# First version of a single-core fused kernel: pre-layernorm, user/item embedding, the two products with the adjacency matrix, output layernorm and residual, synchronised by hand over five engines

A Trainium2 kernel in raw Bass, reviewed for correctness before it was run.

## The reference

~~~python
import numpy as np
import jax
import jax.numpy as jnp
def _softmax(x, axis=-1):
    return jax.nn.softmax(x, axis=axis)
def _gelu(x):
    return jax.nn.gelu(x, approximate=True)
def _silu(x):
    return jax.nn.silu(x)
def _sigmoid(x):
    return jax.nn.sigmoid(x)
def _layernorm(x, axis=-1, eps=1e-05):
    m = jnp.mean(x, axis=axis, keepdims=True)
    v = jnp.var(x, axis=axis, keepdims=True)
    return (x - m) / jnp.sqrt(v + eps)
def _scatter_add(tgt, idx, src, axis=0):
    return tgt.at[idx].add(src)
def _segment_sum(src, seg, n):
    return jax.ops.segment_sum(src, seg, n)
kernel_name = 'mk_adj_preln_d1_adj_r2_351932'
def setup_inputs(seed: int=0):
    np.random.seed(seed)
    _w = jnp.asarray
    def _rec_inputs():
        import jax
        import jax.numpy as jnp
        _gk = jax.random.key(seed)
        x = 0.0001732 + 1 * jax.random.normal(jax.random.fold_in(_gk, 1), (5120, 64), jnp.float32)
        _w = (1.0 + jnp.arange(5120, dtype=jnp.float32)) ** (-0.5)
        _w = _w / _w.mean()
        _pij = jnp.clip(0.00078125 * _w[:, None] * _w[None, :], 0.0, 1.0)
        _a = jax.random.uniform(jax.random.fold_in(_gk, 2), (5120, 5120)) < _pij
        _af = _a.astype(jnp.float32)
        _af = _af * jax.random.uniform(jax.random.fold_in(_gk, 3), (5120, 5120), jnp.float32, 0.05, 0.02)
        adj = _af
        return (x, adj)
    x, adj = _rec_inputs()
    def _L0_gnn_setup():
        import jax, jax.numpy as jnp
        import numpy as np
        N_USERS = 2048
        N_ITEMS = 3072
        EMB = 64
        LN_EPS = 1e-05
        key = jax.random.key(seed)
        ks = jax.random.split(key, 10)
        N = N_USERS + N_ITEMS
        ego = jax.random.normal(ks[0], (N, EMB), jnp.float32)
        adj = (jax.random.uniform(ks[1], (N, N), jnp.float32) < 0.01).astype(jnp.float32) * 0.02
        xav = float(np.sqrt(6.0 / (EMB + EMB)))
        W_u = jax.random.uniform(ks[2], (EMB, EMB), jnp.float32, -xav, xav)
        W_i = jax.random.uniform(ks[3], (EMB, EMB), jnp.float32, -xav, xav)
        diag_u = jax.random.uniform(ks[4], (N_USERS,), jnp.float32, 0.99, 1.01)
        diag_i = jax.random.uniform(ks[5], (N_ITEMS,), jnp.float32, 0.99, 1.01)
        par_u = jax.random.uniform(ks[6], (2,), jnp.float32, 0.0, 0.99)
        par_i = jax.random.uniform(ks[7], (2,), jnp.float32, 0.0, 0.99)
        ln_gamma = jnp.ones((EMB,), jnp.float32)
        ln_beta = jnp.zeros((EMB,), jnp.float32)
        return {'ego_embeddings': ego, 'adj': adj, 'W_u': W_u, 'diag_u': diag_u, 'par_u': par_u, 'W_i': W_i, 'diag_i': diag_i, 'par_i': par_i, 'ln_gamma': ln_gamma, 'ln_beta': ln_beta}
    _L0_gnn_all = _L0_gnn_setup()
    _L0_gnn_in = {k: v for k, v in _L0_gnn_all.items() if k in ('W_u', 'diag_u', 'par_u', 'W_i', 'diag_i', 'par_i', 'ln_gamma', 'ln_beta')}
    del _L0_gnn_all
    return {'x': x, 'adj': adj, 'L0_gnn_W_u': _L0_gnn_in['W_u'], 'L0_gnn_diag_u': _L0_gnn_in['diag_u'], 'L0_gnn_par_u': _L0_gnn_in['par_u'], 'L0_gnn_W_i': _L0_gnn_in['W_i'], 'L0_gnn_diag_i': _L0_gnn_in['diag_i'], 'L0_gnn_par_i': _L0_gnn_in['par_i'], 'L0_gnn_ln_gamma': _L0_gnn_in['ln_gamma'], 'L0_gnn_ln_beta': _L0_gnn_in['ln_beta']}
def reference(x, adj, L0_gnn_W_u, L0_gnn_diag_u, L0_gnn_par_u, L0_gnn_W_i, L0_gnn_diag_i, L0_gnn_par_i, L0_gnn_ln_gamma, L0_gnn_ln_beta):
    import jax
    import jax.numpy as jnp
    def _L0_gnn_ref(ego_embeddings, adj, W_u, diag_u, par_u, W_i, diag_i, par_i, ln_gamma, ln_beta):
        import jax, jax.numpy as jnp
        import numpy as np
        N_USERS = 2048
        N_ITEMS = 3072
        EMB = 64
        LN_EPS = 1e-05
        nu = diag_u.shape[0]
        res = ego_embeddings
        ego_u = ego_embeddings[:nu]
        ego_i = ego_embeddings[nu:]
        u = par_u[0] * par_u[1] * (diag_u[:, None] * ego_u @ W_u) + ego_u
        i = par_i[0] * par_i[1] * (diag_i[:, None] * ego_i @ W_i) + ego_i
        e = jnp.concatenate([u, i], axis=0)
        h = adj @ (adj.T @ e)
        mu = jnp.mean(h, axis=-1, keepdims=True)
        var = jnp.var(h, axis=-1, keepdims=True)
        out = (h - mu) * jax.lax.rsqrt(var + LN_EPS) * ln_gamma + ln_beta + res
        return out
    h = jnp.maximum(_layernorm(x, axis=-1), 0.0)
    x = x + _L0_gnn_ref(h, adj, L0_gnn_W_u, L0_gnn_diag_u, L0_gnn_par_u, L0_gnn_W_i, L0_gnn_diag_i, L0_gnn_par_i, L0_gnn_ln_gamma, L0_gnn_ln_beta)
    return x
_drawn_inputs = setup_inputs
def setup_inputs(seed=0):
    import zlib
    import numpy as np
    out = dict(_drawn_inputs(seed))
    spreads = {'L0_gnn_ln_gamma': (1.0, 0.2), 'L0_gnn_ln_beta': (0.0, 0.1)}
    factors = {'L0_gnn_diag_u': 8.0, 'L0_gnn_W_i': 2.924, 'L0_gnn_diag_i': 8.0}
    for name, (base, spread) in spreads.items():
        noise = np.random.default_rng([zlib.crc32(name.encode()), seed]).standard_normal(out[name].shape)
        drawn = base * np.exp(spread * noise) if base else spread * noise
        out[name] = jnp.asarray(drawn.astype(out[name].dtype))
    for name, factor in factors.items():
        out[name] = (out[name] * factor).astype(out[name].dtype)
    return out
~~~

## The kernel

A first version; none has passed the check yet.

The kernel computes relu(layernorm(x)), the diagonally scaled per-type linear map, h = adj @ (adj.T @ e), and the closing layernorm with both residuals in one pass over ten 512-column panels of adj. Each panel is loaded by rows for the first product. For the second product, half of its rows are transposed in place by TensorE and the other half come from a host-transposed copy. The first product of panel g runs beside the second product of panel g-1, and h stays in five PSUM banks throughout. Every buffer hand-over is a counted semaphore, with rolled loops over the panel pairs.

~~~python
from contextlib import ExitStack
import concourse.bass as bass
from concourse import mybir
P = 128
N = 5120
D = 64
N_USERS = 2048
CHUNK = 512
PANELS = N // CHUNK
BLOCKS = CHUNK // P
GROUPS = N // (2 * CHUNK)
GT = 2 * BLOCKS
TILES = N // P
USER_GROUPS = N_USERS // (2 * CHUNK)
LN_EPS = 1e-5
F32 = mybir.dt.float32
ALU = mybir.AluOpType
ACT = mybir.ActivationFunctionType
AX = mybir.AxisListType
def gnn_layer(nc, x, adj_rows, adj_cols, w_u, w_i, diag, par_u, par_i, gamma, beta, out):
    ctx = ExitStack()
    with ctx:
        def sb(name, shape):
            return ctx.enter_context(nc.sbuf_tensor(name, shape, F32))
        def sem(name):
            return ctx.enter_context(nc.semaphore(name))
        turned = sb("turned", [P, 2, GROUPS, BLOCKS, CHUNK])
        direct = sb("direct", [P, GROUPS, BLOCKS, CHUNK])
        cols = sb("cols", [P, GROUPS, BLOCKS, CHUNK])
        xs = sb("xs", [P, TILES, D])
        e = sb("e", [P, TILES, D])
        ident = sb("ident", [P, P])
        wdiag = sb("wdiag", [P, 2, P])
        diag_s = sb("diag_s", [P, TILES])
        par = sb("par", [P, 2, 2])
        gamma_s = sb("gamma_s", [P, D])
        beta_s = sb("beta_s", [P, D])
        eps = sb("eps", [P, 1])
        centred = sb("centred", [P, 2, GT, D])
        squares = sb("squares", [P, 2, GT, D])
        scaled = sb("scaled", [P, 2, GT, D])
        mean = sb("mean", [P, 2, GT])
        var = sb("var", [P, 2, GT])
        rstd = sb("rstd", [P, 2, GT])
        across = sb("across", [P, 2, CHUNK])
        t_across = sb("t_across", [P, CHUNK])
        t = sb("t", [P, 2, BLOCKS, D])
        h_acc = ctx.enter_context(nc.psum_tensor("h_acc", [P, GROUPS, CHUNK], F32))
        t_acc = ctx.enter_context(nc.psum_tensor("t_acc", [P, CHUNK], F32))
        turn = ctx.enter_context(nc.psum_tensor("turn", [P, 2, CHUNK], F32))
        s_x = [sem(f"s_x{m}") for m in range(GROUPS)]
        s_diag = sem("s_diag")
        s_vectors = sem("s_vectors")
        s_w = sem("s_w")
        s_turned = [[sem(f"s_turned{a}{m}") for m in range(GROUPS)] for a in range(2)]
        s_direct = [sem(f"s_direct{m}") for m in range(GROUPS)]
        s_cols = [sem(f"s_cols{m}") for m in range(GROUPS)]
        s_eps = sem("s_eps")
        s_zero = sem("s_zero")
        s_ident = sem("s_ident")
        s_sum = sem("s_sum")
        s_mean = sem("s_mean")
        s_centred = sem("s_centred")
        s_squares = sem("s_squares")
        s_var = sem("s_var")
        s_std = sem("s_std")
        s_rstd = sem("s_rstd")
        s_scale = sem("s_scale")
        s_h = sem("s_h")
        s_h_across = sem("s_h_across")
        s_h_copied = sem("s_h_copied")
        s_hw = sem("s_hw")
        s_hw_copied = sem("s_hw_copied")
        s_hw_back = sem("s_hw_back")
        s_dhw = sem("s_dhw")
        s_e = sem("s_e")
        s_res = sem("s_res")
        s_res_part = sem("s_res_part")
        s_first_done = sem("s_first_done")
        s_second_done = sem("s_second_done")
        s_turn_full = [sem(f"s_turn_full{b}") for b in range(2)]
        s_turn_kept = [sem(f"s_turn_kept{b}") for b in range(2)]
        s_t_across = sem("s_t_across")
        s_t_back = sem("s_t_back")
        s_t = sem("s_t")
        s_o_across = sem("s_o_across")
        s_o_back = sem("s_o_back")
        s_o_gamma = sem("s_o_gamma")
        s_o_scaled = sem("s_o_scaled")
        s_o_done = sem("s_o_done")
        s_out = sem("s_out")
        TURNS = GROUPS * BLOCKS // 2
        def steps(eng, step):
            step(0, 0, 0)
            step(1, 1, 0)
            with eng.Fori(0, PANELS // 2 - 1) as i:
                step(2 * i + 2, 0, i + 1)
                step(2 * i + 3, 1, i + 1)
            step(PANELS, 0, PANELS // 2)
        def has_first(g):
            return not (isinstance(g, int) and g == PANELS)
        def has_second(g):
            return not (isinstance(g, int) and g == 0)
        def wait_count(eng, s, count):
            if not (isinstance(count, int) and count <= 0):
                eng.wait_ge(s, count)
        block = ctx.enter_context(nc.Block())
        @block.sync
        def _(sp):
            sp.dma_start(xs[:, 0:GT, :], x[:, 0:GT, :]).then_inc(s_x[0], 16)
            sp.dma_start(diag_s[:], diag).then_inc(s_diag, 16)
            for n, v in enumerate((par_u, par_i)):
                sp.dma_start(par[:, n, :], v.partition_broadcast(P)).then_inc(s_diag, 16)
            def step(g, a, half):
                for m in range(GROUPS):
                    if has_first(g):
                        if not isinstance(g, int) or g >= 2:
                            sp.wait_ge(s_second_done, GROUPS * (g - 2) + m + 1)
                        sp.dma_start(turned[:, a, m].rearrange("p b c -> p (b c)"),
                                     adj_rows[g, m, 0]).then_inc(s_turned[a][m], 16)
                        if has_second(g):
                            sp.wait_ge(s_first_done, GROUPS * (g - 1) + m + 1)
                        sp.dma_start(direct[:, m].rearrange("p b c -> p (b c)"),
                                     adj_rows[g, m, 1]).then_inc(s_direct[m], 16)
                    if has_second(g):
                        if not isinstance(g, int) or g >= 2:
                            sp.wait_ge(s_second_done, GROUPS * (g - 2) + m + 1)
                        sp.dma_start(cols[:, m].rearrange("p b c -> p (b c)"),
                                     adj_cols[g - 1, m]).then_inc(s_cols[m], 16)
            steps(sp, step)
            for m in range(GROUPS):
                sp.wait_ge(s_o_done, m + 1)
                sp.dma_start(out[:, GT * m:GT * (m + 1), :], xs[:, GT * m:GT * (m + 1), :]).then_inc(s_out, 16)
            sp.wait_ge(s_out, 16 * GROUPS)
        @block.gpsimd
        def _(pool):
            nc.gpsimd.memset(eps[:], LN_EPS).then_inc(s_eps, 1)
            nc.gpsimd.memset(ident[:], 0.0).then_inc(s_zero, 1)
            nc.gpsimd.memset(wdiag[:], 0.0).then_inc(s_zero, 1)
            pool.wait_ge(s_zero, 1)
            nc.gpsimd.affine_select(out=ident[:], in_=ident[:], compare_op=ALU.not_equal, fill=1.0, base=0,
                                    pattern=[[-1, P]], channel_multiplier=1).then_inc(s_ident, 1)
            pool.wait_ge(s_vectors, 32)
            for m in range(GROUPS):
                tiles = slice(GT * m, GT * (m + 1))
                pool.wait_ge(s_x[m], 16)
                pool.wait_ge(s_centred, m + 1)
                nc.gpsimd.tensor_tensor(xs[:, tiles, :], xs[:, tiles, :],
                                        beta_s[:].unsqueeze(1).to_broadcast([P, GT, D]),
                                        ALU.add).then_inc(s_res_part, 1)
                pool.wait_ge(s_res_part, m + 1)
                pool.wait_ge(s_h, m + 1)
                nc.gpsimd.tensor_tensor(xs[:, tiles, :], xs[:, tiles, :], e[:, tiles, :], ALU.add).then_inc(s_res, 1)
            for m in range(GROUPS):
                n = GROUPS + m
                pool.wait_ge(s_centred, n + 1)
                if m >= 2:
                    pool.wait_ge(s_o_scaled, m - 1)
                nc.gpsimd.tensor_tensor(scaled[:, n % 2], centred[:, n % 2],
                                        gamma_s[:].unsqueeze(1).to_broadcast([P, GT, D]),
                                        ALU.mult).then_inc(s_o_gamma, 1)
        @block.scalar
        def _(act):
            for m in range(1, GROUPS):
                act.dma_start(xs[:, GT * m:GT * (m + 1), :], x[:, GT * m:GT * (m + 1), :]).then_inc(s_x[m], 16)
            act.wait_ge(s_zero, 2)
            for n, w in enumerate((w_u, w_i)):
                for d in range(2):
                    act.dma_start(wdiag[D * d:D * (d + 1), n, D * d:D * (d + 1)], w).then_inc(s_w, 16)
            act.dma_start(gamma_s[:], gamma.partition_broadcast(P)).then_inc(s_vectors, 16)
            act.dma_start(beta_s[:], beta.partition_broadcast(P)).then_inc(s_vectors, 16)
            def square(n):
                act.wait_ge(s_centred, n + 1)
                if n >= 2:
                    act.wait_ge(s_var, n - 1)
                nc.scalar.activation(squares[:, n % 2], centred[:, n % 2], ACT.Square).then_inc(s_squares, 1)
            def std(n):
                act.wait_ge(s_var, n + 1)
                if n == 0:
                    act.wait_ge(s_eps, 1)
                nc.scalar.activation(var[:, n % 2], var[:, n % 2], ACT.Sqrt, bias=eps[:],
                                     scale=1.0 / D).then_inc(s_std, 1)
            def h_across(m):
                act.wait_ge(s_h_across, m + 1)
                if m >= 2:
                    act.wait_ge(s_hw_back, m - 1)
                nc.scalar.copy(across[:, m % 2], h_acc[:, m]).then_inc(s_h_copied, 1)
            def hw_across(m):
                act.wait_ge(s_hw, m + 1)
                nc.scalar.copy(across[:, m % 2], h_acc[:, m]).then_inc(s_hw_copied, 1)
            def step(g, a, half):
                for m in range(GROUPS):
                    if isinstance(g, int) and g == 0 and m + 1 < GROUPS:
                        layer_input(m + 1)
                    if has_first(g):
                        if m == GROUPS - 1:
                            act.wait_ge(s_first_done, GROUPS * (g + 1))
                            nc.scalar.copy(t_across[:], t_acc[:]).then_inc(s_t_across, 1)
                        for b in range(1, BLOCKS, 2):
                            act.wait_ge(s_turn_full[1], TURNS * g + 2 * m + b // 2 + 1)
                            nc.scalar.copy(turned[:, a, m, :, P * b:P * (b + 1)],
                                           turn[:, 1].rearrange("p (k r) -> p k r", k=BLOCKS)
                                           ).then_inc(s_turn_kept[1], 1)
            def layer_input(m):
                square(m)
                std(m)
                h_across(m)
                hw_across(m)
            layer_input(0)
            steps(act, step)
            for m in range(GROUPS):
                act.wait_ge(s_second_done, GROUPS * (PANELS - 1) + m + 1)
                if m >= 2:
                    act.wait_ge(s_o_back, m - 1)
                nc.scalar.copy(across[:, m % 2], h_acc[:, m]).then_inc(s_o_across, 1)
                square(GROUPS + m)
                std(GROUPS + m)
        @block.vector
        def _(dve):
            def normalise(n, source):
                nc.vector.tensor_reduce(mean[:, n % 2], source, AX.X, ALU.add).then_inc(s_sum, 1)
                dve.wait_ge(s_sum, n + 1)
                nc.vector.tensor_scalar(mean[:, n % 2], mean[:, n % 2], 1.0 / D, None, ALU.mult).then_inc(s_mean, 1)
                dve.wait_ge(s_mean, n + 1)
                nc.vector.tensor_tensor(centred[:, n % 2], source,
                                        mean[:, n % 2].unsqueeze(2).to_broadcast([P, GT, D]),
                                        ALU.subtract).then_inc(s_centred, 1)
            def variance(n):
                dve.wait_ge(s_squares, n + 1)
                nc.vector.tensor_reduce(var[:, n % 2], squares[:, n % 2], AX.X, ALU.add).then_inc(s_var, 1)
                dve.wait_ge(s_std, n + 1)
                nc.vector.reciprocal(rstd[:, n % 2], var[:, n % 2]).then_inc(s_rstd, 1)
                dve.wait_ge(s_rstd, n + 1)
                return rstd[:, n % 2].unsqueeze(2).to_broadcast([P, GT, D])
            def layer_input(m):
                dve.wait_ge(s_x[m], 16)
                normalise(m, xs[:, GT * m:GT * (m + 1), :])
                r = variance(m)
                nc.vector.scalar_tensor_tensor(e[:, GT * m:GT * (m + 1), :], centred[:, m % 2], 0.0, r,
                                               ALU.max, ALU.mult).then_inc(s_h, 1)
            def embed(m):
                tiles = slice(GT * m, GT * (m + 1))
                dve.wait_ge(s_hw_back, m + 1)
                nc.vector.tensor_tensor(scaled[:, m % 2], h_acc[:, m].rearrange("p (k d) -> p k d", d=D),
                                        diag_s[:, tiles].unsqueeze(2).to_broadcast([P, GT, D]),
                                        ALU.mult).then_inc(s_dhw, 1)
                dve.wait_ge(s_dhw, m + 1)
                dve.wait_ge(s_res, m + 1)
                nc.vector.tensor_tensor(e[:, tiles, :], scaled[:, m % 2], e[:, tiles, :], ALU.add).then_inc(s_e, 1)
            def keep_turn(g, a, m, b):
                dve.wait_ge(s_turn_full[0], TURNS * g + 2 * m + b // 2 + 1)
                nc.vector.tensor_copy(turned[:, a, m, :, P * b:P * (b + 1)],
                                      turn[:, 0].rearrange("p (k r) -> p k r", k=BLOCKS)
                                      ).then_inc(s_turn_kept[0], 1)
            def step(g, a, half):
                for m in range(GROUPS):
                    if has_first(g):
                        prologue = isinstance(g, int) and g == 0 and m + 1 < GROUPS
                        if prologue:
                            layer_input(m + 1)
                        keep_turn(g, a, m, 0)
                        if prologue:
                            embed(m + 1)
                        if m == GROUPS - 1:
                            dve.wait_ge(s_t_back, g + 1)
                            nc.vector.tensor_reduce(t[:, a],
                                                    t_acc[:].rearrange("p (b s d) -> p b d s", b=BLOCKS, s=2),
                                                    AX.X, ALU.add).then_inc(s_t, 1)
                        keep_turn(g, a, m, 2)
            layer_input(0)
            dve.wait_ge(s_diag, 48)
            for n, (lo, hi) in enumerate(((0, N_USERS // P), (N_USERS // P, TILES))):
                nc.vector.tensor_scalar(diag_s[:, lo:hi], diag_s[:, lo:hi], par[:, n, 0:1], par[:, n, 1:2],
                                        ALU.mult, ALU.mult).then_inc(s_scale, 1)
            dve.wait_ge(s_scale, 2)
            embed(0)
            steps(dve, step)
            for m in range(GROUPS):
                n = GROUPS + m
                dve.wait_ge(s_o_back, m + 1)
                normalise(n, turn[:, m % 2].rearrange("p (k d) -> p k d", d=D))
                r = variance(n)
                dve.wait_ge(s_o_gamma, m + 1)
                nc.vector.tensor_tensor(scaled[:, n % 2], scaled[:, n % 2], r, ALU.mult).then_inc(s_o_scaled, 1)
                dve.wait_ge(s_o_scaled, m + 1)
                dve.wait_ge(s_res, GROUPS)
                res = xs[:, GT * m:GT * (m + 1), :].rearrange("p (s b) d -> p b s d", s=2)
                nc.vector.tensor_tensor(res, scaled[:, n % 2].rearrange("p (b s) d -> p b s d", s=2), res,
                                        ALU.add).then_inc(s_o_done, 1)
        @block.tensor
        def _(pe):
            def h_turn(m):
                if m == 0:
                    pe.wait_ge(s_ident, 1)
                pe.wait_ge(s_h, m + 1)
                for b in range(BLOCKS):
                    last = nc.tensor.transpose(h_acc[:, m, P * b:P * (b + 1)],
                                               e[:, GT * m + 2 * b:GT * m + 2 * b + 2, :]
                                               .rearrange("p k d -> p (k d)"), ident[:])
                last.then_inc(s_h_across, 1)
            def h_weights(m):
                if m == 0:
                    pe.wait_ge(s_w, 64)
                pe.wait_ge(s_h_copied, m + 1)
                nc.tensor.matmul(h_acc[:, m], wdiag[:, int(m >= USER_GROUPS)], across[:, m % 2],
                                 start=True, stop=True).then_inc(s_hw, 1)
            def hw_turn(m):
                pe.wait_ge(s_hw_copied, m + 1)
                for b in range(BLOCKS):
                    last = nc.tensor.transpose(h_acc[:, m, P * b:P * (b + 1)],
                                               across[:, m % 2, P * b:P * (b + 1)], ident[:])
                last.then_inc(s_hw_back, 1)
            def first(g, a, half, m):
                pe.wait_ge(s_turned[a][m], 16 * (half + 1))
                pe.wait_ge(s_direct[m], 16 * (g + 1))
                if isinstance(g, int) and g == 0:
                    pe.wait_ge(s_e, m + 1)
                if m == 0 and has_second(g):
                    pe.wait_ge(s_t, g)
                for k in range(BLOCKS):
                    for s, rows in enumerate((turned[:, a, m, k], direct[:, m, k])):
                        last = nc.tensor.matmul(t_acc[D * s:D * (s + 1), :], e[:, GT * m + BLOCKS * s + k, :], rows,
                                                start=(m == 0 and k == 0),
                                                stop=(m == GROUPS - 1 and k == BLOCKS - 1))
                last.then_inc(s_first_done, 1)
            def turn_block(g, a, m, b):
                wait_count(pe, s_turn_kept[b % 2], TURNS * g + 2 * m + b // 2)
                for k in range(BLOCKS):
                    last = nc.tensor.transpose(turn[:, b % 2, P * k:P * (k + 1)],
                                               turned[:, a, m, k, P * b:P * (b + 1)], ident[:])
                last.then_inc(s_turn_full[b % 2], 1)
            def second(g, a, half, m, blocks):
                if blocks[0] == 0:
                    pe.wait_ge(s_cols[m], 16 * g)
                    for b in range(2):
                        pe.wait_ge(s_turn_kept[b], TURNS * (g - 1) + 2 * m + 2)
                    if m == 0:
                        pe.wait_ge(s_t, g)
                for b in blocks:
                    for s, rows in enumerate((turned[:, 1 - a, m, :, P * b:P * (b + 1)], cols[:, m, b])):
                        last = nc.tensor.matmul(h_acc[D * s:D * (s + 1), m], t[:, 1 - a, b, :], rows,
                                                start=(isinstance(g, int) and g == 1 and b == 0),
                                                stop=(isinstance(g, int) and g == PANELS and b == BLOCKS - 1),
                                                skip_group_check=True)
                if blocks[-1] == BLOCKS - 1:
                    last.then_inc(s_second_done, 1)
            def t_turn(g):
                pe.wait_ge(s_t_across, g + 1)
                for b in range(BLOCKS):
                    last = nc.tensor.transpose(t_acc[:, P * b:P * (b + 1)], t_across[:, P * b:P * (b + 1)], ident[:])
                last.then_inc(s_t_back, 1)
            def step(g, a, half):
                for m in range(GROUPS):
                    prologue = isinstance(g, int) and g == 0 and m + 1 < GROUPS
                    if has_first(g):
                        first(g, a, half, m)
                        if prologue:
                            h_turn(m + 1)
                        turn_block(g, a, m, 0)
                        if prologue:
                            h_weights(m + 1)
                        turn_block(g, a, m, 1)
                        if prologue:
                            hw_turn(m + 1)
                    if has_second(g):
                        second(g, a, half, m, (0, 1))
                    if has_first(g):
                        if m == GROUPS - 1:
                            t_turn(g)
                        turn_block(g, a, m, 2)
                        turn_block(g, a, m, 3)
                    if has_second(g):
                        second(g, a, half, m, (2, 3))
                    if not has_first(g) and m >= 1:
                        out_turn(m - 1)
            def out_turn(m):
                pe.wait_ge(s_o_across, m + 1)
                if m >= 2:
                    pe.wait_ge(s_centred, GROUPS + m - 1)
                else:
                    pe.wait_ge(s_turn_kept[m], TURNS * PANELS)
                for b in range(BLOCKS):
                    last = nc.tensor.transpose(turn[:, m % 2, P * b:P * (b + 1)],
                                               across[:, m % 2, P * b:P * (b + 1)], ident[:])
                last.then_inc(s_o_back, 1)
            h_turn(0)
            h_weights(0)
            hw_turn(0)
            steps(pe, step)
            out_turn(GROUPS - 1)
def kernel(x, adj, L0_gnn_W_u, L0_gnn_diag_u, L0_gnn_par_u, L0_gnn_W_i, L0_gnn_diag_i, L0_gnn_par_i,
           L0_gnn_ln_gamma, L0_gnn_ln_beta):
    import concourse.bacc as bacc
    import numpy as np
    from concourse.bass_utils import run_bass_kernel_spmd
    def tiles(v):
        v = np.asarray(v)
        return np.ascontiguousarray(np.swapaxes(v.reshape(TILES, P, *v.shape[1:]), 0, 1))
    by_rows = np.asarray(adj).reshape(GROUPS, 2, BLOCKS, P, PANELS, CHUNK)
    by_cols = np.asarray(adj).reshape(GROUPS, 2, CHUNK, PANELS, BLOCKS, P)[:, 1]
    arrays = {
        "x": tiles(x),
        "adj_rows": np.ascontiguousarray(by_rows.transpose(4, 0, 1, 3, 2, 5)).reshape(
            PANELS, GROUPS, 2, P, BLOCKS * CHUNK),
        "adj_cols": np.ascontiguousarray(by_cols.transpose(2, 0, 4, 3, 1)).reshape(
            PANELS, GROUPS, P, BLOCKS * CHUNK),
        "w_u": np.asarray(L0_gnn_W_u),
        "w_i": np.asarray(L0_gnn_W_i),
        "diag": tiles(np.concatenate([np.asarray(L0_gnn_diag_u), np.asarray(L0_gnn_diag_i)])),
        "par_u": np.asarray(L0_gnn_par_u),
        "par_i": np.asarray(L0_gnn_par_i),
        "gamma": np.asarray(L0_gnn_ln_gamma),
        "beta": np.asarray(L0_gnn_ln_beta),
    }
    nc = bacc.Bacc("TRN2", target_bir_lowering=False, num_devices=1)
    ins = [nc.dram_tensor(name, a.shape, F32, kind="ExternalInput").ap() for name, a in arrays.items()]
    out = nc.dram_tensor("out", (P, TILES, D), F32, kind="ExternalOutput").ap()
    gnn_layer(nc, *ins, out)
    got = run_bass_kernel_spmd(nc, [arrays], core_ids=[0]).results[0]["out"]
    return np.ascontiguousarray(np.swapaxes(got, 0, 1)).reshape(N, D)
~~~

## The check

The check is the build for the chip, then a run in the instruction-level simulator with its race detector on. The run must end, and the outputs must be finite and agree with the reference within bounds. The ways it can end:

A. it passes
B. a data race: two accesses to the same memory (SBUF, PSUM or DRAM) that nothing orders, a PSUM bank conflict among them
C. a semaphore race: a wait that different increments can meet, or an increment or clear that is not ordered with a wait and can change what the wait sees
D. deadlock or hang: instructions wait on each other for ever, whether the build finds the cycle, the simulator stops, or the run times out
E. NaN or inf turns up in an output or on the way
F. wrong values: finite, but they differ from the reference by more than the check allows
G. a read of memory that was never written or still holds another tile's data, or an access out of bounds
H. the build refuses the kernel: no space, an operand or instruction that the hardware rules do not allow, or a check of the builder such as low-precision accumulation
I. the chip stops the program with an error

## The review, before the run

**Space.** SBUF comes to about 207,220 bytes per partition: 163,840 for `turned`, `direct` and `cols`, 20,480 for `xs` and `e`, and about 22,900 for the rest. That is under the roughly 208 KiB usable. PSUM is `h_acc` 5 banks, `t_acc` 1 and `turn` 2, exactly eight. About 64 semaphores are used.

**Panel loads.** `turned[:, a, m]` is refilled for panel g after `s_second_done >= GROUPS*(g-2)+m+1`. Step g-1 raises exactly that value when it finishes panel g-2. PE has by then also waited for both `s_turn_kept` counts, so the in-place copies are covered. `direct[m]` waits for `s_first_done >= GROUPS*(g-1)+m+1`, its last reader. `cols[m]` waits for the same `s_second_done` value as `turned`. Load counts match: `16*(half+1)` with half = g//2, `16*(g+1)` and `16*g`. Only one DMA is in flight per semaphore, so no partial count can satisfy a wait.

**Turn banks.** Each parity gets two blocks per group and 10 per panel (`TURNS`). PE waits for `TURNS*g+2*m+b//2` kept, and the copier waits for one more than that in `s_turn_full`. DVE owns bank 0 and ACT bank 1. In-place writes touch only block b's columns, after `first` has read them. `out_turn` waits for 100 kept (10×10) for m<2. For later m it waits for `s_centred >= GROUPS+m-1`, the last DVE read of that bank.

**t_acc.** The order is first matmuls, ACT copy, `t_turn`, DVE reduce, next `first`. `s_first_done`, `s_t_across`, `s_t_back` and `s_t` chain these. `t` has two slots, and the slot written in step g+2 follows all of step g+1's matmuls in PE order.

**h_acc.** In the prologue each bank passes PE→ACT→PE→ACT→PE→DVE. `first(0,m)` waits for `s_e`, so `embed` has read the bank before `second` starts it at g=1. `start` is set for b=0 only, separately on partitions 0–63 and 64–127. Those are different quadrants, and the Trainium skill's "PSUM — Partial Sum Buffer" page says clearing written-bits stays within the quadrants written.

**Output buffers.** Pool writes `scaled[n%2]` after `s_o_scaled >= m-1`, although the last reader two rounds back signals `s_o_done`. Pool also waits for `s_centred >= n+1`. DVE raises that after the older residual add in program order, so the read is finished. `centred` is protected from Pool by `s_o_gamma`, `across` by `s_hw_back` and `s_o_back`, and `squares` by `s_var`. `xs` is protected by `s_centred`, `s_res_part` and `s_res`.

**Semaphore meaning.** `s_zero` is raised twice by Pool while Pool waits for 1. Both increments come from one in-order queue, with the `ident` memset first. `s_diag`, `s_w`, `s_vectors` and `s_out` are waited for only at their full totals.

**Deadlock.** Step 0 was traced. DVE runs `layer_input(m+1)`, keep 0, `embed(m+1)`, keep 2. PE runs `first`, `h_turn`, turn 0, `h_weights`, turn 1, `hw_turn`, turns 2 and 3. ACT runs `layer_input(m+1)`, then the odd keeps. Each wait needs only earlier work. At m=4 ACT copies `t_acc` before the odd keeps, and PE asks for it after turn 1. In the tail, `out_turn(m-1)` follows `second(10,m)` and needs ACT's earlier copy and the `s_turn_kept` or `s_centred` count named above.

**Layout and numerics.** Row tile 8m+4s+k matches `adj_rows`, `e` and the host transposes. The output's (b s) order is undone by `"p (s b) d -> p b s d"`. Block-diagonal `wdiag` with lhsT=W gives h@W. Groups 0 and 1 are users, 2048 rows. Everything is fp32, the variance is two-pass, and eps enters inside the square root. `ident`, `wdiag` and `eps` are written before use.

**Least trusted place.** The `second` matmul takes `rows` of shape [128, 4, 128] into a [64, 512] output, and `first` keeps two interleaved groups open in one bank without `skip_group_check`. Both are legal for the machine: 512 columns, separate quadrants. Only a strict builder or simulator check would object. Register-valued waits in the rolled loops carry a smaller risk of the same kind.

Chances: A 68%, B 8%, C 4%, D 4%, E 1%, F 4%, G 2%, H 8%, I 1%.

Forecast: A

## The result

The version passed the check.

## Why

The pass settles the verdict. No run with a part left out is shown, so each statement below of what would go wrong is reasoned from the code and not run.

**Refill of the panel buffers.** SP loads panel g into `turned[:, a, m]` after `sp.wait_ge(s_second_done, GROUPS * (g - 2) + m + 1)`. Step g-1 works on panel g-2, the last user of that slot, and brings the semaphore to exactly `GROUPS*(g-2)+m+1`. The increment sits under `if blocks[-1] == BLOCKS - 1:`, so it comes only after blocks 2 and 3. Raised after blocks 0 and 1, it would have let the load overwrite columns that `second` still had to read. The in-place copies are covered as well, because `second` first waits for both `s_turn_kept` counts at `TURNS * (g - 1) + 2 * m + 2`.

**In-place transpose.** `first` reads the whole of `turned[:, a, m]` ahead of `turn_block` on PE. A copy of block b starts only after the `s_turn_full` increment of that block's last transpose, and it writes only columns `P * b:P * (b + 1)`. Later blocks keep their untransposed columns until their own turn.

**Hand-over of `t`.** DVE writes `t[:, a]` after `dve.wait_ge(s_t_back, g + 1)`. PE issues `t_turn(g)` after every `second` of step g-1, the previous readers of that slot. In the other direction `pe.wait_ge(s_t, g)` holds back the next `first` and `second`. With a single slot, `second` on blocks 2 and 3 of the last group would have met the new write.

**Open accumulations in `h_acc`.** Each of the five banks holds two groups through ten panels. `start` is true only for g == 1 and b == 0, once for partitions 0–63 and once for 64–127. These are separate quadrants, so neither start clears the other's written-bits. A start at the first block of every panel would have thrown away the earlier panels and given wrong values.

**`e` and `xs` in the prologue.** Pool adds the not yet embedded `e` to `xs` and raises `s_res`. `embed` waits `dve.wait_ge(s_res, m + 1)` before it overwrites `e`. Without that wait the residual would race with the embedding. Pool's own write to `xs` waits for `s_centred`, which DVE raises after its last layernorm read of that slice.

**`scaled` at the end.** Pool's wait on `s_o_scaled` does not cover the residual add that reads `scaled` last. The wait `pool.wait_ge(s_centred, n + 1)` does: the increment for n = GROUPS+m comes from a DVE instruction after the residual add of group m-1, and so after that of m-2.

**Row order.** `turn` holds (b, s, d) while the tiles lie as (s, b). The view `"p (s b) d -> p b s d"` on `xs` matches the two. Without it, finite rows would land in the wrong tiles.

**Progress.** On the last group of a step, ACT copies `t_acc` before its odd keeps, and PE asks for that copy at `t_turn`, after it has filled turn 1. DVE reduces between keep 0 and keep 2. No engine waits for something that stands behind its own wait.

The evidence does not give the numerical margin. It also does not show how the detector treats order that rests on one engine's queue, as for `scaled` and for `s_zero`; it shows only that neither was reported.

## On a chip

A chip run is not shown, so fp32 matmul and ScalarE `Sqrt` accuracy on silicon remain open; the Trainium skill's "ScalarE: Activation LUTs" page gives `Sqrt` a loose error budget. By the code, the reuse of `scaled` leans on the DVE queue finishing in order, and nothing shown tests that on hardware.

## The review in hindsight

The forecast was right. The deciding step was to work out each reuse as a count against its last reader, for example "Step g-1 raises exactly that value when it finishes panel g-2", and to do so, or at least to name the guarding semaphore, for most of the buffers that come round again. It did not name `mean`, `var`, `rstd` and `t_across`, which are reused as well.

The best single step was on `scaled`. The review saw that Pool waits on a semaphore raised before the last reader, and did not stop at that suspicious wait. It found the second wait, on `s_centred`, that closes the gap.

Its doubt about a builder check on the interleaved groups in `first`, which lack `skip_group_check`, did not come true: the build and the simulator accepted them. The register-valued waits in the rolled loops were named as a risk, with the counts given as formulas in g; these formulas hold for the loop values too.

## What to carry to other kernels

When a hand-synchronised kernel reuses a buffer, find the last reader of the old contents and check that the awaited count can be reached only after it. If the nearest wait names an earlier event, look for a second wait on the same path before calling it a race.

Where two accumulation groups share a PSUM bank, check which quadrants each start touches: the Trainium skill's "PSUM — Partial Sum Buffer" page says groups in different quadrants are independent, and those in one quadrant are not.
